# A change to a kernel

A Trainium2 kernel in raw Bass. Each change is traced through the code before it is run; then its result is given, and at the end why.

## The inputs

The reference program's inputs, by name, type and shape:

~~~text
L0_attn_hidden_states: float32 [2, 1024, 512]
L0_attn_Wq: float32 [384, 512]
L0_attn_Wk: float32 [384, 512]
L0_attn_Wv: float32 [384, 512]
L0_attn_Wo: float32 [512, 384]
L0_attn_Wb: float32 [6, 512]
L0_attn_Wa: float32 [6, 512]
L0_attn_Wg: float32 [384, 512]
L0_attn_conv_q: float32 [384, 4]
L0_attn_conv_k: float32 [384, 4]
L0_attn_conv_v: float32 [384, 4]
L0_attn_o_norm_w: float32 [64]
L0_attn_A_log: float32 [6]
L0_attn_dt_bias: float32 [6]
L0_ffn_gate_W_packed: int32 [4096, 256]
L0_ffn_gate_scales: float32 [4096, 16]
L0_ffn_up_W_packed: int32 [4096, 256]
L0_ffn_up_scales: float32 [4096, 16]
L0_ffn_down_W_packed: int32 [512, 2048]
L0_ffn_down_scales: float32 [512, 128]
L1_attn_wq_d: float32 [512, 64]
L1_attn_wkv_d: float32 [512, 64]
L1_attn_wq_u: float32 [64, 256]
L1_attn_wk_u: float32 [64, 256]
L1_attn_wv_u: float32 [64, 512]
L1_attn_wo: float32 [512, 512]
L1_ffn_w_gate: float32 [512, 2048]
L1_ffn_w_up: float32 [512, 2048]
L1_ffn_w_down: float32 [2048, 512]
~~~

## The kernel

This version passes the check below. Parts that the changes do not touch are left out, as marked.

~~~python
from contextlib import ExitStack
import numpy as np
import concourse.bass as bass
from concourse import mybir
F32 = mybir.dt.float32
F32R = mybir.dt.float32r
F16 = mybir.dt.float16
BF16 = mybir.dt.bfloat16
I32 = mybir.dt.int32
ALU = mybir.AluOpType
ACT = mybir.ActivationFunctionType
AX = mybir.AxisListType
P = 128
BATCH, SEQ, DIM = 2, 1024, 512
TOKENS = BATCH * SEQ
TILES = TOKENS // P
KT = DIM // P
TB = 512
# ... lines 19 to 21 left out
class Scope:
    def __init__(self, nc, prefix):
        self.nc, self.prefix, self.stack, self.sems = nc, prefix, ExitStack(), []
# ... lines 25 to 32 left out
    def sb(self, name, shape, dt=F32):
        return self.stack.enter_context(self.nc.sbuf_tensor(f"{self.prefix}_{name}", shape, dt))
    def ps(self, name, shape, dt=F32):
        return self.stack.enter_context(self.nc.psum_tensor(f"{self.prefix}_{name}", shape, dt))
    def sem(self, name):
        self.sems.append(self.nc.alloc_semaphore(name=f"{self.prefix}_{name}"))
        return self.sems[-1]
    def block(self):
        return self.stack.enter_context(self.nc.Block())
def matmul3(pe, out, w_hi, w_lo, x_hi, x_lo, start, stop):
    pe.matmul(out, w_hi, x_hi, start=start, stop=False)
    pe.matmul(out, w_hi, x_lo, start=False, stop=False)
    return pe.matmul(out, w_lo, x_hi, start=False, stop=stop)
# ... lines 46 to 55 left out
        normed = s.sb("normed", [P, 2, DIM])
        turned = [s.ps(f"turned{b}", [P, KT, P]) for b in range(2)]
        stats_done, moments, rstd_done = s.sem("stats_done"), s.sem("moments"), s.sem("rstd_done")
        const_ready = s.sem("const_ready")
        normed_done, turned_done = s.sem("normed_done"), s.sem("turned_done")
        hi_done, lo_done = s.sem("hi_done"), s.sem("lo_done")
        block = s.block()
        @block.gpsimd
        def _(pool):
            pool.memset(power[:], -0.5).then_inc(const_ready, 1)
            pool.wait_ge(const_ready, 1)
            pool.wait_ge(moments, 7)
            pool.tensor_tensor(rstd[:], var[:], power[:], ALU.pow).then_inc(rstd_done, 1)
# ... lines 69 to 90 left out
            def low(i, b):
                dve.wait_ge(hi_done, i + 1)
                cols = bass.ts(i, P)
                dve.tensor_tensor(feat_lo[:, :, cols], turned[b][:], feat_hi[:, :, cols].bitcast(F32),
                                  ALU.subtract).then_inc(lo_done, 1)
# ... lines 96 to 101 left out
        def _(pe):
            pe.sem_inc(turned_done, 2)
            with pe.Fori(0, TILES // 2) as i:
                for b in range(2):
                    pe.wait_ge(normed_done, 2 * i + b + 1)
                    pe.wait_ge(lo_done, 2 * i + b + 1)
                    for kt in range(KT):
                        last = pe.transpose(turned[b][:, kt, :], normed[:, b, feature_tiles(kt)], ident[:])
                    last.then_inc(turned_done, 1)
        @block.scalar
        def _(act):
            with act.Fori(0, TILES // 2) as i:
                for b in range(2):
                    act.wait_ge(turned_done, 2 * i + b + 3)
                    act.copy(feat_hi[:, :, bass.ts(2 * i + b, P)], turned[b][:]).then_inc(hi_done, 1)
# ... lines 117 to 124 left out
        scale = s.sb("scale", [P, FP4_COLS])
        bits = s.sb("bits", [P, FP4_COLS], I32)
# ... lines 127 to 136 left out
        loaded = s.sem("loaded")
# ... lines 138 to 143 left out
        block = s.block()
# ... lines 145 to 286 left out
            def body(it, last):
                for t in range(STEPS):
                    n = STEPS * it + t
                    if not (last and t == STEPS - 1):
                        nxt = t + 1
                        gate_up(n + 1, 2 * it + nxt // BLOCKS, (nxt // BLOCKS) % 2, nxt % BLOCKS)
                    down(n, t // BLOCKS, t)
# ... lines 294 to 298 left out
KEY = HEADS0 * HEAD_DIM0
CT = KEY // P
CHUNK = P
CHUNKS = SEQ // CHUNK
BH = BATCH * HEADS0
# ... lines 304 to 310 left out
    return np.ascontiguousarray(np.stack([np.asarray(m, np.float32) for m in out], 1))
# ... lines 312 to 322 left out
        arrived = s.sem("arrived")
# ... lines 324 to 327 left out
        block = s.block()
        @block.sync
        def _(sp):
            sp.dma_start(taps[:], conv_w.rearrange("p i t -> p (i t)")).then_inc(arrived, 16)
            for tile in range(CT):
                for q in range(3):
                    if tile:
                        sp.wait_ge(w_lo_done, 3 * (tile - 1) + q + 1)
                    sp.dma_start(w32[q][:], w_qkv[tile, q]).then_inc(arrived_w[q], 16)
        @block.gpsimd
        def _(pool):
            pool.memset(padded[:, :, 0:CONV - 1], 0.0).then_inc(zeroed, 1)
# ... lines 340 to 414 left out
        rows = s.sb("rows", [P, KEY + 2 * HEADS0])
# ... lines 416 to 420 left out
        arrived = s.sem("arrived")
# ... lines 422 to 425 left out
        block = s.block()
        @block.sync
        def _(sp):
            sp.dma_start(w32[:], w_gate.rearrange("k p n -> p k n")).then_inc(arrived, 16)
            sp.dma_start(rows[:], head_rows.partition_broadcast(P)).then_inc(arrived, 16)
        @block.gpsimd
        def _(pool):
            with pool.Fori(0, TILES // 2) as i:
                for b in range(2):
                    pool.wait_ge(product_done, 2 * i + b + 1)
                    cols = bass.ts(2 * i + b, P)
                    pool.tensor_copy(tile_hi[:, b], feat_hi[:, :, cols]).then_inc(tiled, 1)
                    pool.tensor_copy(tile_lo[:, b], feat_lo[:, :, cols]).then_inc(tiled, 1)
# ... lines 439 to 499 left out
def delta_rule(nc, stream, ident, mask, hidden, qkv, beta, decay, w_out):
    with Scope(nc, "dr") as s:
# ... lines 502 to 519 left out
        att = s.sb("att", [P, BH, P])
# ... lines 521 to 528 left out
        arrived, residual_in = s.sem("arrived"), s.sem("residual_in")
# ... lines 530 to 532 left out
        turned, sums_done, dlog_done, fm_turned, kk_done, qk_done, t0_turned = (
            s.sem(x) for x in ("turned", "sums_done", "dlog_done", "fm_turned", "kk_done", "qk_done", "t0_turned"))
        y_ps, z_ps, w_ps, u_ps, o_ps, state_ps, o_turned, out_ps = (
            s.sem(x) for x in ("y_ps", "z_ps", "w_ps", "u_ps", "o_ps", "state_ps", "o_turned", "out_ps"))
# ... lines 537 to 539 left out
        summed, normed, scaled, small, a_done, att_done, tt_done, y_done, t_done = (
            s.sem(x) for x in ("summed", "normed", "scaled", "small", "a_done", "att_done", "tt_done", "y_done", "t_done"))
# ... lines 542 to 544 left out
        block = s.block()
# ... lines 546 to 566 left out
        def _(sp):
            sp.dma_start(w32, w_out.rearrange("(k p) n -> p k n", p=P)).then_inc(arrived, 16)
            with sp.Fori(0, CHUNKS) as c:
                for b in range(BATCH):
                    sp.wait_ge(gated, 2 * c + b + 1)
                    rows = hidden[bass.ds((b * CHUNKS + c) * P, P), :]
                    sp.dma_start(stream[:, tile_of(b, c), :], rows).then_inc(residual_in, 16)
# ... lines 574 to 639 left out
        def _(dve):
# ... lines 641 to 644 left out
            with dve.Fori(0, CHUNKS) as c:
# ... lines 646 to 724 left out
                for b in range(BATCH):
                    dve.wait_ge(out_ps, 2 * c + b + 1)
                    row = stream[:, tile_of(b, c), :]
                    bank = banks[(7, 0)[b]][:].rearrange("p (o n) -> p o n", o=1)
                    dve.tensor_tensor(row, row, bank, ALU.add).then_inc(written, 1)
        @block.tensor
        def _(pe):
            pe.wait_ge(w_lo_done, 1)
            pe.wait_ge(const_done, 2)
            with pe.Fori(0, CHUNKS) as c:
# ... lines 735 to 761 left out
                for kind, done in ((0, kk_done), (1, qk_done)):
                    pe.wait_ge(fm_done, 6 * c + 6)
                    for i in (0, 1, 2, 3, 4, 5, 6, 7, 8, 10, 9, 11):
                        b, h = divmod(i, HEADS0)
                        bank, col = (i % 2, i // 2) if i < 8 else (2, i - 8)
# ... lines 767 to 780 left out
                for level in range(LEVELS):
# ... lines 782 to 793 left out
                    for f in range(FOURS):
                        pe.wait_ge(y_done, FOURS * (LEVELS * c + level) + f + 1)
                        for j in range(4):
                            i = 4 * f + j
                            cols = slice(j * P, (j + 1) * P)
# ... lines 799 to 839 left out
                for b in range(BATCH):
# ... lines 841 to 844 left out
                    last.then_inc(out_ps, 1)
# ... lines 846 to 855 left out
HEADS1, HALF, HEAD_DIM1, LATENT = 16, 16, 32, 64
QUAD = 4
QUADS = HEADS1 // QUAD
QTILES = SEQ // P
STACK = 4 * HALF
def latents(nc, feat_hi, feat_lo, w_down, w_value, lat_hi, lat_lo, values):
    with Scope(nc, "lat") as s:
        wd32 = s.sb("wd32", [P, KT, P])
        wv32 = s.sb("wv32", [P, DIM])
        wd_hi, wd_lo = s.sb("wd_hi", [P, KT, P], F32R), s.sb("wd_lo", [P, KT, P], F32R)
        wv_hi, wv_lo = s.sb("wv_hi", [P, DIM], F32R), s.sb("wv_lo", [P, DIM], F32R)
        lat_ps = [s.ps(f"lat{b}", [P, TB]) for b in range(2)]
        val_ps = [s.ps(f"val{b}", [P, DIM]) for b in range(2)]
        arrived = s.sem("arrived")
        w_hi_done, w_lo_done = s.sem("w_hi_done"), s.sem("w_lo_done")
        lat_done, val_done = s.sem("lat_done"), s.sem("val_done")
        hi_done, lo_done = s.sem("hi_done"), s.sem("lo_done")
# ... lines 873 to 878 stand in the diff
            sp.dma_start(wv32[KV, :], w_value).then_inc(arrived, 16)
        @block.scalar
        def _(act):
            act.wait_ge(arrived, 32)
            act.copy(wd_hi[:], wd32[:]).then_inc(w_hi_done, 1)
            act.copy(wv_hi[KV, :], wv32[KV, :]).then_inc(w_hi_done, 1)
            for b in range(BLOCKS):
                act.wait_ge(lat_done, b + 1)
# ... lines 887 to 893 stand in the diff
            dve.wait_ge(w_hi_done, 2)
            dve.tensor_tensor(wd_lo[:], wd32[:], wd_hi[:].bitcast(F32), ALU.subtract).then_inc(w_lo_done, 1)
            dve.tensor_tensor(wv_lo[KV, :], wv32[KV, :], wv_hi[KV, :].bitcast(F32),
                              ALU.subtract).then_inc(w_lo_done, 1)
            for b in range(BLOCKS):
                dve.wait_ge(hi_done, b + 1)
                cols = slice(b * TB, (b + 1) * TB)
                dve.tensor_tensor(lat_lo[:, cols], lat_ps[b % 2][:], lat_hi[:, cols].bitcast(F32),
# ... lines 902 to 909 stand in the diff
            pe.wait_ge(w_lo_done, 2)
            for b in range(BLOCKS):
                if b >= 2:
                    pe.wait_ge(lo_done, b - 1)
                cols = slice(b * TB, (b + 1) * TB)
                for kt in range(KT):
                    last = matmul3(pe, lat_ps[b % 2][:], wd_hi[:, kt, :], wd_lo[:, kt, :],
                                   feat_hi[:, kt, cols], feat_lo[:, kt, cols], kt == 0, kt == KT - 1)
                last.then_inc(lat_done, 1)
            for i in range(TILES):
                if i % SUB == 0:
                    pe.wait_ge(lo_done, i // SUB + 1)
                if i >= 2:
                    pe.wait_ge(val_lo_done, i - 1)
# ... lines 924 to 1143 stand in the diff
        w32 = s.sb("w32", [P, kts, DIM])
        w_hi, w_lo = s.sb("w_hi", [P, kts, DIM], F32R), s.sb("w_lo", [P, kts, DIM], F32R)
        source = s.sb("source", [P, 2, width])
        x_hi, x_lo = s.sb("x_hi", [P, 2, kts, P], F32R), s.sb("x_lo", [P, 2, kts, P], F32R)
        turned = [s.ps(f"turned{b}", [P, kts, P]) for b in range(2)]
        out_ps = [s.ps(f"out{b}", [P, DIM]) for b in range(2)]
        arrived, w_hi_done, w_lo_done = s.sem("arrived"), s.sem("w_hi_done"), s.sem("w_lo_done")
        source_done, turned_done = s.sem("source_done"), s.sem("turned_done")
        hi_done, lo_done, out_done, added = (s.sem(x) for x in ("hi_done", "lo_done", "out_done", "added"))
        block = s.block()
        @block.sync
        def _(sp):
# ... lines 1156 to 1165 stand in the diff
            act.copy(w_hi[:], w32[:]).then_inc(w_hi_done, 1)
            with act.Fori(0, TILES // 2) as i:
                for b in range(2):
                    act.wait_ge(turned_done, 2 * i + b + 3)
                    act.wait_ge(out_done, 2 * i + b + 1)
                    act.copy(x_hi[:, b], turned[b][:]).then_inc(hi_done, 1)
        @block.vector
        def _(dve):
            dve.wait_ge(w_hi_done, 1)
            dve.tensor_tensor(w_lo[:], w32[:], w_hi[:].bitcast(F32), ALU.subtract).then_inc(w_lo_done, 1)
            dve.sem_inc(lo_done, 2)
            dve.sem_inc(added, 2)
            with dve.Fori(0, TILES // 2) as i:
                for b in range(2):
                    dve.wait_ge(hi_done, 2 * i + b + 1)
                    dve.tensor_tensor(x_lo[:, b], turned[b][:], x_hi[:, b].bitcast(F32),
                                      ALU.subtract).then_inc(lo_done, 1)
                for b in range(2):
                    dve.wait_ge(out_done, 2 * i + b + 3)
                    tile = stream[:, bass.ds(2 * i + b, 1), :]
                    dve.tensor_tensor(tile, tile, out_ps[b][:], ALU.add).then_inc(added, 1)
        @block.tensor
        def _(pe):
            pe.sem_inc(turned_done, 2)
            pe.sem_inc(out_done, 2)
            pe.wait_ge(w_lo_done, 1)
            with pe.Fori(0, TILES // 2) as i:
                for b in range(2):
                    pe.wait_ge(source_done, 2 * i + b + 1)
                    pe.wait_ge(lo_done, 2 * i + b + 1)
                    for k in range(kts):
                        last = pe.transpose(turned[b][:, k, :], source[:, b, k * P:(k + 1) * P], ident[:])
                    last.then_inc(turned_done, 1)
                for b in range(2):
                    pe.wait_ge(lo_done, 2 * i + b + 3)
                    pe.wait_ge(added, 2 * i + b + 1)
                    for k in range(kts):
                        last = matmul3(pe, out_ps[b][:], x_hi[:, b, k, :], x_lo[:, b, k, :],
# ... lines 1204 to 1220 stand in the diff
def sparse_feed_forward(nc, stream, feat_hi, feat_lo, weights):
    with Scope(nc, "sp") as s:
        WIDE = 4 * DIM
        staged = [s.sb(f"staged{b}", [P, WIDE]) for b in range(2)]
        w_hi = [s.sb(f"w_hi{q}", [P, WIDE], F32R) for q in range(3)]
        w_lo = [s.sb(f"w_lo{q}", [P, WIDE], F32R) for q in range(3)]
        silu = s.sb("silu", [P, 2, TB])
        hidden = s.sb("hidden", [P, 4, TB])
        size = s.sb("size", [P, 4, TB])
        beats = s.sb("beats", [P, 6, TB], BF16)
        wins = s.sb("wins", [P, 4, TB], BF16)
        h_hi = s.sb("h_hi", [P, 4, TB], F32R)
        h_lo = s.sb("h_lo", [P, 4, TB], F32R)
        gate_ps = [s.ps(f"gate{b}", [P, TB]) for b in range(2)]
        up_ps = [s.ps(f"up{b}", [P, TB]) for b in range(2)]
        down_ps = [s.ps(f"down{b}", [P, DIM]) for b in range(SUB)]
        arrived = [s.sem(f"arrived{q}") for q in range(3)]
# ... lines 1238 to 1243 left out
        block = s.block()
        @block.sync
        def _(sp):
            def load(group, part, slot):
                sp.dma_start(staged[slot][:], weights[bass.ds(group, 1), part, :, :]
                             .rearrange("g p c -> (g p) c")).then_inc(arrived[part], 16)
# ... lines 1250 to 1261 left out
        def _(dve):
# ... lines 1263 to 1269 left out
            def add(n, tb):
# ... lines 1271 to 1274 left out
            def body(g, first, last):
# ... lines 1276 to 1318 left out
        def _(act):
# ... lines 1320 to 1323 left out
            def body(g, last):
# ... lines 1325 to 1351 left out
        def _(pe):
            pe.sem_inc(down_done, SUB)
            def gate_up(n, g, tb):
                pe.wait_ge(w_hi_done, 3 * g + 2)
                pe.wait_ge(w_lo_done, 3 * g + 2)
                cols = slice(tb * TB, (tb + 1) * TB)
# ... lines 1358 to 1380 left out
            def body(g, last):
                for tb in range(BLOCKS):
                    n = BLOCKS * g + tb
                    nxt = tb + 1
                    if not (last and nxt == BLOCKS):
                        gate_up(n + 1, g + nxt // BLOCKS, nxt % BLOCKS)
                    down(n, g, tb)
# ... lines 1388 to 1394 left out
        stream = s.sb("stream", [P, TILES, DIM])
        ident = s.sb("ident", [P, P])
        arrived, stored = s.sem("arrived"), s.sem("stored")
# ... lines 1398 to 1401 left out
                def _(sp):
                    sp.dma_start(stream[:], hidden.rearrange("(i p) d -> p i d", p=P)).then_inc(arrived, 16)
                    sp.dma_start(ident[:], ident_in).then_inc(arrived, 16)
                    sp.dma_start(mask[:], masks_in).then_inc(arrived, 16)
                    sp.wait_ge(arrived, 48)
# ... lines 1407 to 1418 left out
            def _(sp):
                sp.dma_start(out.rearrange("(i p) d -> p i d", p=P), stream[:]).then_inc(stored, 16)
                sp.wait_ge(stored, 16)
def rotary_tables():
    inverse = (1.0 / 10000.0 ** (np.arange(0, HALF, 2, dtype=np.float32) / HALF)).astype(np.float32)
# ... lines 1424 to 1453 left out
        at = slice(side * LATENT, (side + 1) * LATENT)
        for which, cols in enumerate((w, w[..., swapped])):
# ... lines 1456 to 1486 left out
~~~

## The check

Each version is built for the chip and then run in the instruction-level simulator with its race detector on. The run must end, and the outputs must be finite and agree with the reference within bounds. A version can fail by a data race, a semaphore race, a deadlock, NaN or inf, wrong values, a read of memory that it has not written, or a refusal by the build. The simulator fills memory that was never written with NaN and refuses most reads of bytes that still belong to an earlier tile.

## Change 1, to the kernel above

~~~diff
--- before.py
+++ after.py
@@ -873,6 +873,9 @@
         val_hi_done, val_lo_done = s.sem("val_hi_done"), s.sem("val_lo_done")
         block = s.block()
         KV = slice(LATENT, 2 * LATENT)
+        def values_of(i, half):
+            b, tile = divmod(i, QTILES)
+            return values[:, QUADS * b:QUADS * (b + 1), tile, :, half * HEAD_DIM1:(half + 1) * HEAD_DIM1]
         @block.sync
         def _(sp):
             sp.dma_start(wd32[:], w_down.rearrange("(k p) n -> p k n", p=P)).then_inc(arrived, 16)
@@ -887,7 +890,7 @@
                 act.copy(lat_hi[:, b * TB:(b + 1) * TB], lat_ps[b % 2][:]).then_inc(hi_done, 1)
             for i in range(TILES):
                 act.wait_ge(val_done, i + 1)
-                act.copy(values[:, i, :, 0, :], val_ps[i % 2][:].rearrange("p (h d) -> p h d", h=HEADS1))\
+                act.copy(values_of(i, 0), val_ps[i % 2][:].rearrange("p (q h d) -> p q h d", q=QUADS, h=QUAD))\
                    .then_inc(val_hi_done, 1)
         @block.vector
         def _(dve):
@@ -902,8 +905,8 @@
                                   ALU.subtract).then_inc(lo_done, 1)
             for i in range(TILES):
                 dve.wait_ge(val_hi_done, i + 1)
-                dve.tensor_tensor(values[:, i, :, 1, :], val_ps[i % 2][:].rearrange("p (h d) -> p h d", h=HEADS1),
-                                  values[:, i, :, 0, :].bitcast(F32), ALU.subtract).then_inc(val_lo_done, 1)
+                dve.tensor_tensor(values_of(i, 1), val_ps[i % 2][:].rearrange("p (q h d) -> p q h d", q=QUADS, h=QUAD),
+                                  values_of(i, 0).bitcast(F32), ALU.subtract).then_inc(val_lo_done, 1)
         @block.tensor
         def _(pe):
             pe.wait_ge(w_hi_done, 2)
@@ -924,220 +927,327 @@
                 cols = slice(i * P, (i + 1) * P)
                 matmul3(pe, val_ps[i % 2][:], lat_hi[KV, cols], lat_lo[KV, cols], wv_hi[KV, :], wv_lo[KV, :],
                         True, True).then_inc(val_done, 1)
-def softmax_heads(nc, ident, lat_hi, lat_lo, values, w_up, cos_sin, mixed):
-    with Scope(nc, "att") as s:
-        wu32 = s.sb("wu32", [P, 2 * P])
-        wu_hi, wu_lo = s.sb("wu_hi", [P, 2 * P], F32R), s.sb("wu_lo", [P, 2 * P], F32R)
+def rotated_heads(nc, lat_hi, lat_lo, w_up, cos_sin, rotated):
+    with Scope(nc, "rot") as s:
+        wu32 = s.sb("wu32", [P, QUADS, 2 * P])
+        wu_hi, wu_lo = s.sb("wu_hi", [P, QUADS, 2 * P], F32R), s.sb("wu_lo", [P, QUADS, 2 * P], F32R)
         tables = s.sb("tables", [P, 2, SEQ])
-        rot_hi, rot_lo = s.sb("rot_hi", [P, SEQ], F32R), s.sb("rot_lo", [P, SEQ], F32R)
-        q_stack = [s.sb(f"q_stack{b}", [P, SEQ], F32R) for b in range(2)]
-        k_stack = [s.sb(f"k_stack{b}", [P, SEQ], F32R) for b in range(2)]
-        head_values = s.sb("head_values", [P, 2, QTILES, 2 * HEAD_DIM1], F32R)
-        probs = s.sb("probs", [P, 2, SEQ])
-        part = probs
-        rot = part[:, 0, :]
-        pt_hi, pt_lo = s.sb("pt_hi", [P, 2, QTILES, P], F32R), s.sb("pt_lo", [P, 2, QTILES, P], F32R)
-        neg_max, total, inverse = s.sb("neg_max", [P, 4]), s.sb("total", [P, 4]), s.sb("inverse", [P, 4])
-        high_part = s.sb("high_part", [P, 2, HEAD_DIM1])
-        scores = [s.ps(f"scores{b}", [P, 2, TB]) for b in range(2)]
-        turned = [s.ps(f"turned{b}", [P, 4, P]) for b in range(2)]
-        out_ps = [s.ps(f"out{b}", [P, 2 * HEAD_DIM1]) for b in range(2)]
-        arrived = s.sem("arrived")
-        quad_arrived = s.sem("quad_arrived")
-        wu_hi_done, wu_lo_done = s.sem("wu_hi_done"), s.sem("wu_lo_done")
+        part = s.sb("part", [P, 2, SEQ])
+        rot = s.sb("rot", [P, 2, SEQ])
+        rot_hi, rot_lo = s.sb("rot_hi", [P, 2, SEQ], F32R), s.sb("rot_lo", [P, 2, SEQ], F32R)
+        product = [s.ps(f"product{b}", [P, 2, TB]) for b in range(4)]
+        arrived, wu_hi_done, wu_lo_done = s.sem("arrived"), s.sem("wu_hi_done"), s.sem("wu_lo_done")
         proj_done, part_done, rot_done = s.sem("proj_done"), s.sem("part_done"), s.sem("rot_done")
         rot_hi_done, rot_lo_done = s.sem("rot_hi_done"), s.sem("rot_lo_done")
-        stacked = [s.sem(f"stacked{b}") for b in range(2)]
-        score_done, max_done, exp_done = s.sem("score_done"), s.sem("max_done"), s.sem("exp_done")
-        turned_done, hi_done, lo_done = s.sem("turned_done"), s.sem("hi_done"), s.sem("lo_done")
-        out_done, inverse_done, high_part_done, normed = (s.sem(x) for x in ("out_done", "inverse_done", "high_part_done", "normed"))
-        values_ready = s.sem("values_ready")
+        stored = [s.sem(f"stored{x}") for x in range(2)]
         block = s.block()
-        TPI = QUAD * QTILES
-        STACK_DMAS = 2 * 2 * 4
         def passes(engine, body):
             with engine.Fori(0, BATCH) as b:
-                with engine.Fori(0, QUADS) as quad:
+                for quad in range(QUADS):
                     body(QUADS * b + quad, b, quad)
         @block.sync
         def _(sp):
+            sp.dma_start(wu32[:], w_up.rearrange("q p n -> p q n")).then_inc(arrived, 16)
             sp.dma_start(tables[:], cos_sin).then_inc(arrived, 16)
-            sp.sem_inc(stacked[1], 16 * STACK_DMAS)
-            def stack(n, pair):
-                for j in (2 * pair, 2 * pair + 1):
-                    for m in range(4):
-                        rows = slice((j % 2) * STACK + m * HALF, (j % 2) * STACK + (m + 1) * HALF)
-                        for first, dst, low in ((0, q_stack[pair], m >= 2), (LATENT, k_stack[pair], m % 2)):
-                            src = (rot_lo if low else rot_hi)[first + j * HALF:first + (j + 1) * HALF, :]
-                            sp.dma_start(dst[rows, :].bitcast(F32), src.bitcast(F32)).then_inc(stacked[pair], 16)
+            for x in range(2):
+                sp.sem_inc(stored[x], 32)
+            for n in range(BATCH * QUADS):
+                for which, half, done in ((0, rot_hi, rot_hi_done), (1, rot_lo, rot_lo_done)):
+                    sp.wait_ge(done, n + 1)
+                    sp.dma_start(rotated[n, which], half[:, n % 2, :].bitcast(F32)).then_inc(stored[n % 2], 16)
+            for x in range(2):
+                sp.wait_ge(stored[x], 32 * BATCH * QUADS // 2 + 32)
+        @block.tensor
+        def _(pe):
+            pe.sem_inc(proj_done, 4)
+            pe.wait_ge(wu_lo_done, 1)
             def body(n, b, quad):
-                sp.wait_ge(wu_lo_done, n + 1)
-                sp.dma_start(wu32[:], w_up[bass.ds(quad, 1), :, :].rearrange("q p n -> (q p) n")).then_inc(quad_arrived, 16)
-                sp.wait_ge(rot_lo_done, n + 1)
-                sp.wait_ge(score_done, TPI * n + TPI // 2)
-                stack(n, 0)
-                sp.wait_ge(score_done, TPI * n + TPI)
-                stack(n, 1)
-            passes(sp, body)
+                for x in range(2):
+                    pe.wait_ge(part_done, 2 * n + x + 1)
+                    bank = product[2 * (quad % 2) + x]
+                    for half in range(2):
+                        cols = bass.ds(b * SEQ + half * TB, TB)
+                        last = matmul3(pe, bank[:, half, :], wu_hi[:, quad, x * P:(x + 1) * P],
+                                       wu_lo[:, quad, x * P:(x + 1) * P], lat_hi[:, cols], lat_lo[:, cols], True, True)
+                    last.then_inc(proj_done, 1)
+            passes(pe, body)
+        @block.vector
+        def _(dve):
+            dve.wait_ge(wu_hi_done, 1)
+            dve.tensor_tensor(wu_lo[:], wu32[:], wu_hi[:].bitcast(F32), ALU.subtract).then_inc(wu_lo_done, 1)
+            dve.sem_inc(part_done, 4)
+            def body(n, b, quad):
+                for x in range(2):
+                    dve.wait_ge(proj_done, 2 * n + x + 5)
+                    dve.wait_ge(rot_done, n + 1)
+                    dve.tensor_tensor(part[:, x, :], product[2 * (quad % 2) + x][:].rearrange("p a t -> p (a t)"),
+                                      tables[:, x, :], ALU.mult).then_inc(part_done, 1)
+                dve.wait_ge(rot_hi_done, n + 1)
+                dve.tensor_tensor(rot_lo[:, quad % 2, :], rot[:, quad % 2, :], rot_hi[:, quad % 2, :].bitcast(F32),
+                                  ALU.subtract).then_inc(rot_lo_done, 1)
+            passes(dve, body)
         @block.gpsimd
         def _(pool):
+            pool.sem_inc(rot_done, 1)
             def body(n, b, quad):
-                for j in range(QUAD):
-                    pool.wait_ge(out_done, TPI * n + QTILES * (j + 1))
-                    src = values[:, bass.ts(b, QTILES), bass.ds(QUAD * quad + j, 1), :, :]
-                    pool.tensor_copy(head_values[:, j % 2, :, :].rearrange("p t (a d) -> p t a d", a=2),
-                                     src.rearrange("p t h a d -> p t (h a) d")).then_inc(values_ready, 1)
+                pool.wait_ge(part_done, 2 * n + 6)
+                pool.wait_ge(stored[quad % 2], 32 * (QUADS // 2 * b + quad // 2) + 32)
+                pool.tensor_tensor(rot[:, quad % 2, :], part[:, 0, :], part[:, 1, :], ALU.add).then_inc(rot_done, 1)
             passes(pool, body)
         @block.scalar
         def _(act):
+            act.wait_ge(arrived, 32)
+            act.copy(wu_hi[:], wu32[:]).then_inc(wu_hi_done, 1)
+            def body(n, b, quad):
+                act.wait_ge(rot_done, n + 2)
+                act.copy(rot_hi[:, quad % 2, :], rot[:, quad % 2, :]).then_inc(rot_hi_done, 1)
+            passes(act, body)
+OUT_ROWS = 2 * HEAD_DIM1 + 1
+OUT_COLS = OUT_ROWS + 1
+LOW_POOL = 640
+AHEAD = QTILES + 2
+def softmax_heads(nc, ident, values, rotated, mixed):
+    with Scope(nc, "att") as s:
+        q_stack = [s.sb(f"q_stack{j}", [P, SEQ], F32R) for j in range(QUAD)]
+        k_stack = [s.sb(f"k_stack{j}", [P, SEQ], F32R) for j in range(QUAD)]
+        top = [s.sb(f"top{b}", [P, STACK + QTILES]) for b in range(2)]
+        head_values = s.sb("head_values", [P, 2, QTILES, OUT_COLS], F32R)
+        probs = s.sb("probs", [P, 2, SEQ])
+        p_hi, p_lo = s.sb("p_hi", [P, 2, SEQ], F32R), s.sb("p_lo", [P, 2, SEQ], F32R)
+        out_t = s.sb("out_t", [P, 2, TB])
+        inverse = s.sb("inverse", [P, QTILES])
+        parts = s.sb("parts", [P, 2, QTILES, HEAD_DIM1])
+        q_scores, k_scores = s.ps("q_scores", [P, 2, TB]), s.ps("k_scores", [P, 2, TB])
+        out_ps = [s.ps(f"out{b}", [P, TB]) for b in range(2)]
+        turned = s.ps("turned", [P, 2, TB])
+        loaded = [s.sem(f"loaded{j}") for j in range(QUAD)]
+        ones_done = s.sem("ones_done")
+        a_done, max_done, top_turned, top_done = (s.sem(x) for x in ("a_done", "max_done", "top_turned", "top_done"))
+        b_done, exp_done, hi_done, lo_dve, lo_pool = (s.sem(x) for x in ("b_done", "exp_done", "hi_done", "lo_dve", "lo_pool"))
+        values_ready, out_done, copied_act, copied_dve = (s.sem(x) for x in ("values_ready", "out_done", "copied_act", "copied_dve"))
+        out_turned, inverse_done, parts_done, mixed_done = (s.sem(x) for x in ("out_turned", "inverse_done", "parts_done", "mixed_done"))
+        block = s.block()
+        PASSES = BATCH * QUADS
+        T = QTILES
+        TOP = slice(STACK, STACK + T)
+        def passes(engine, body):
+            body(0, True, False)
+            with engine.Fori(1, PASSES - 1) as n:
+                body(n, False, False)
+            body(PASSES - 1, False, True)
+        @block.sync
+        def _(sp):
+            for n in range(PASSES):
+                for j in range(QUAD):
+                    if n:
+                        sp.wait_ge(b_done, T * (QUAD * (n - 1) + j + 1))
+                    for first, dst, which, copies in ((0, q_stack[j], 0, 0), (0, q_stack[j], 1, 0),
+                                                      (LATENT, k_stack[j], 0, P * SEQ), (LATENT, k_stack[j], 1, P * SEQ)):
+                        at = rotated[n, 0 if copies else which, first + HALF * j:first + HALF * (j + 1), :]
+                        src = bass.AP(tensor=at.tensor, offset=at.offset, ap=[[copies, 2], [SEQ, HALF], [1, SEQ]])
+                        rows = slice(which * STACK // 2, (which + 1) * STACK // 2)
+                        sp.dma_start(dst[rows, :].bitcast(F32), src).then_inc(loaded[j], 16)
+        @block.gpsimd
+        def _(pool):
+            def values_of(n, j, buffer):
+                pool.tensor_copy(head_values[:, buffer, :, 0:2 * HEAD_DIM1],
+                                 values[:, bass.ds(n, 1), :, j, :].rearrange("p o t d -> p (o t) d"))\
+                    .then_inc(values_ready, 1)
+            def low(n, j, t):
+                at = T * (QUAD * n + j) + t
+                pool.wait_ge(hi_done, at + 1)
+                pool.tensor_tensor(p_lo[:, t % 2, 0:LOW_POOL], probs[:, t % 2, 0:LOW_POOL],
+                                   p_hi[:, t % 2, 0:LOW_POOL].bitcast(F32), ALU.subtract).then_inc(lo_pool, 1)
+            def add_parts(n, j):
+                g = QUAD * n + j
+                pool.wait_ge(parts_done, 2 * g + 2)
+                dst = mixed[:, bass.ds(n, 1), :, HEAD_DIM1 * j:HEAD_DIM1 * (j + 1)].rearrange("p o t d -> p (o t) d")
+                pool.tensor_tensor(dst, parts[:, 0], parts[:, 1], ALU.add).then_inc(mixed_done, 1)
+            def body(n, first, last):
+                for j in range(QUAD):
+                    g = QUAD * n + j
+                    for t in range(T):
+                        low(n, j, t)
+                        if t == 1 and not (last and j == QUAD - 1):
+                            if not (first and j == 0):
+                                pool.wait_ge(out_done, T * g)
+                            values_of(n + (j + 1) // QUAD, (j + 1) % QUAD, (j + 1) % 2)
+                        if t == 4 and not (first and j == 0):
+                            add_parts(n + (j - 1) // QUAD, (j - 1) % QUAD)
+            values_of(0, 0, 0)
+            passes(pool, body)
+            add_parts(PASSES - 1, QUAD - 1)
+        @block.scalar
+        def _(act):
             act.preload_act_table(ACT.Exp)
-            act.sem_inc(exp_done, 4)
-            def weights(n, quad):
-                act.wait_ge(proj_done, 2 * n + 2)
-                act.wait_ge(quad_arrived, 16 * n + 16)
-                act.copy(wu_hi[:], wu32[:]).then_inc(wu_hi_done, 1)
-            def exps(n, t):
-                at = TPI * n + t
-                act.wait_ge(max_done, at + 1)
-                act.wait_ge(turned_done, 2 * (at + 1))
-                act.wait_ge(inverse_done, at + 1)
-                act.activation(probs[:, t % 2, :], scores[t % 2][:], ACT.Exp, bias=neg_max[:, t % 4:t % 4 + 1],
-                               accum_out=total[:, t % 4:t % 4 + 1]).then_inc(exp_done, 1)
-            def highs(n, t):
-                at = TPI * n + t
-                act.wait_ge(out_done, at + QTILES * 2 - 1)
-                for half in range(2):
-                    act.wait_ge(turned_done, 2 * at + half + 5)
-                    act.copy(pt_hi[:, t % 2, 4 * half:4 * half + 4, :], turned[half][:]).then_inc(hi_done, 1)
-            def body(n, b, quad):
-                weights(n, quad)
-                act.wait_ge(rot_done, n + 1)
-                act.wait_ge(stacked[1], 16 * STACK_DMAS * (n + 1))
-                act.copy(rot_hi[:], rot).then_inc(rot_hi_done, 1)
-                for t in range(TPI):
-                    exps(n, t)
-                    if t:
-                        highs(n, t - 1)
-                highs(n, TPI - 1)
+            def copy_out(g, first):
+                act.wait_ge(out_done, T * (g + 1))
+                if not first:
+                    act.wait_ge(out_turned, g)
+                act.copy(out_t[0:OUT_COLS, 0, :], out_ps[0][0:OUT_COLS, :]).then_inc(copied_act, 1)
+            def body(n, first, last):
+                for j in range(QUAD):
+                    g = QUAD * n + j
+                    for t in range(T):
+                        at = T * g + t
+                        early = first and j == 0
+                        act.wait_ge(b_done, at + 1)
+                        if not (early and t < 2):
+                            act.wait_ge(lo_dve, at - 1)
+                            act.wait_ge(lo_pool, at - 1)
+                        act.activation(probs[:, t % 2, :], k_scores[:], ACT.Exp).then_inc(exp_done, 1)
+                        if t == 1 and not early:
+                            copy_out(g - 1, first and j == 1)
+                        act.wait_ge(exp_done, at + 1)
+                        if not (early and t < 2):
+                            act.wait_ge(out_done, at - 1)
+                        act.copy(p_hi[:, t % 2, :], probs[:, t % 2, :]).then_inc(hi_done, 1)
             passes(act, body)
+            copy_out(QUAD * PASSES - 1, False)
         @block.vector
         def _(dve):
-            dve.sem_inc(inverse_done, 4)
-            dve.sem_inc(lo_done, 2)
-            dve.sem_inc(normed, 2)
-            def maxima(n, t):
-                at = TPI * n + t
-                dve.wait_ge(score_done, at + TPI + 1)
-                dve.wait_ge(exp_done, at + 1)
-                dve.tensor_reduce(neg_max[:, t % 4:t % 4 + 1], scores[t % 2][:], AX.XY, ALU.max,
+            for b in range(2):
+                dve.memset(top[b][:], 0.0).then_inc(ones_done, 1)
+            for j in range(QUAD):
+                dve.memset(k_stack[j][TOP, :], 1.0).then_inc(ones_done, 1)
+            dve.memset(head_values[:, :, :, 2 * HEAD_DIM1:], 1.0).then_inc(ones_done, 1)
+            dve.wait_ge(ones_done, 2)
+            def maximum(g, buffer, t, first):
+                if t == 0 and not first:
+                    dve.wait_ge(top_turned, g - 1)
+                dve.wait_ge(a_done, T * g + t + 1)
+                dve.tensor_reduce(top[buffer][:, STACK + t:STACK + t + 1], q_scores[:], AX.XY, ALU.max,
                                   negate=True).then_inc(max_done, 1)
-            def lows(n, t):
-                at = TPI * n + t
-                for half in range(2):
-                    dve.wait_ge(hi_done, 2 * at + half + 1)
-                    dve.tensor_tensor(pt_lo[:, t % 2, 4 * half:4 * half + 4, :], turned[half][:],
-                                      pt_hi[:, t % 2, 4 * half:4 * half + 4, :].bitcast(F32),
-                                      ALU.subtract).then_inc(lo_done, 1)
-                dve.wait_ge(exp_done, at + 5)
-                dve.reciprocal(inverse[:, t % 4:t % 4 + 1], total[:, t % 4:t % 4 + 1]).then_inc(inverse_done, 1)
-            def normalise_out(n, b, quad, t):
-                at = TPI * n + t
-                dve.wait_ge(out_done, at + 2 * QTILES + 1)
-                dve.wait_ge(inverse_done, at + 5)
-                dve.wait_ge(normed, at + 1)
-                scale = inverse[:, t % 4:t % 4 + 1]
-                dve.tensor_scalar(high_part[:, t % 2, :], out_ps[t % 2][:, 0:HEAD_DIM1], scale, None,
-                                  ALU.mult).then_inc(high_part_done, 1)
-                dve.wait_ge(high_part_done, at + 1)
-                j, tile = t // QTILES, t % QTILES
-                dst = mixed[:, bass.ds(QTILES * b + tile, 1), bass.ds(P * quad + HEAD_DIM1 * j, HEAD_DIM1)]
-                dve.scalar_tensor_tensor(out=dst, in0=out_ps[t % 2][:, HEAD_DIM1:], scalar=scale,
-                                         in1=high_part[:, t % 2, :], op0=ALU.mult, op1=ALU.add).then_inc(normed, 1)
-            def body(n, b, quad):
-                dve.wait_ge(wu_hi_done, n + 1)
-                dve.tensor_tensor(wu_lo[:], wu32[:], wu_hi[:].bitcast(F32),
-                                  ALU.subtract).then_inc(wu_lo_done, 1)
+            def spread_top(g, j):
+                dve.wait_ge(top_turned, g + 1)
+                tile = turned[TOP, 0, 0:P].unsqueeze(1).broadcast_to([T, T, P])
+                own = ident[TOP, TOP].unsqueeze(2).broadcast_to([T, T, P])
+                dve.tensor_tensor(q_stack[j][TOP, :].rearrange("r (t q) -> r t q", t=T), tile, own,
+                                  ALU.mult).then_inc(top_done, 1)
+            def low(at, buffer):
+                dve.wait_ge(hi_done, at + 1)
+                dve.tensor_tensor(p_lo[:, buffer, LOW_POOL:], probs[:, buffer, LOW_POOL:],
+                                  p_hi[:, buffer, LOW_POOL:].bitcast(F32), ALU.subtract).then_inc(lo_dve, 1)
+            def copy_out(g, first):
+                dve.wait_ge(out_done, T * (g + 1))
+                if not first:
+                    dve.wait_ge(out_turned, g)
+                dve.tensor_copy(out_t[0:OUT_COLS, 1, :], out_ps[1][0:OUT_COLS, :]).then_inc(copied_dve, 1)
+            def normalise_out(g, first):
+                dve.wait_ge(out_turned, g + 1)
+                out = turned[:, :, 0:T // 2 * OUT_COLS].rearrange("p a (t d) -> p a t d", d=OUT_COLS)
+                by_tile = "p (a t) d -> p a t d"
+                if not first:
+                    dve.wait_ge(parts_done, 2 * g)
+                    dve.wait_ge(mixed_done, g)
+                dve.reciprocal(inverse[:].rearrange("p (a t) -> p a t", a=2), out[:, :, :, OUT_ROWS - 1])\
+                   .then_inc(inverse_done, 1)
+                dve.wait_ge(inverse_done, g + 1)
+                spread = inverse[:].unsqueeze(2).broadcast_to([P, T, HEAD_DIM1]).rearrange(by_tile, a=2)
                 for x in range(2):
-                    dve.wait_ge(proj_done, 2 * n + x + 3)
-                    dve.tensor_tensor(part[:, x, :], scores[x][:].rearrange("p a t -> p (a t)"), tables[:, x, :],
-                                      ALU.mult).then_inc(part_done, 1)
-                dve.wait_ge(part_done, 2 * n + 2)
-                dve.tensor_tensor(rot, part[:, 0, :], part[:, 1, :], ALU.add).then_inc(rot_done, 1)
-                dve.wait_ge(rot_hi_done, n + 1)
-                dve.tensor_tensor(rot_lo[:], rot, rot_hi[:].bitcast(F32), ALU.subtract).then_inc(rot_lo_done, 1)
-                maxima(n, 0)
-                for t in range(TPI):
-                    if t + 1 < TPI:
-                        maxima(n, t + 1)
-                    if t:
-                        lows(n, t - 1)
-                    if t >= 2:
-                        normalise_out(n, b, quad, t - 2)
-                lows(n, TPI - 1)
-                normalise_out(n, b, quad, TPI - 2)
-                normalise_out(n, b, quad, TPI - 1)
-            dve.sem_inc(wu_lo_done, 1)
-            dve.wait_ge(arrived, 16)
+                    dve.tensor_tensor(parts[:, x].rearrange(by_tile, a=2),
+                                      out[:, :, :, HEAD_DIM1 * x:HEAD_DIM1 * (x + 1)], spread,
+                                      ALU.mult).then_inc(parts_done, 1)
+            def body(n, first, last):
+                for j in range(QUAD):
+                    g = QUAD * n + j
+                    early = first and j == 0
+                    for t in range(T):
+                        if not (early and t == 0):
+                            low(T * g + t - 1, (t - 1) % 2)
+                        ahead, tile = divmod(t + AHEAD, T)
+                        if t == 1 and not early:
+                            copy_out(g - 1, first and j == 1)
+                        if not (last and j + ahead >= QUAD):
+                            maximum(g + ahead, (j + ahead) % 2, tile, first and j + ahead < 2)
+                        if t == 3 and not early:
+                            normalise_out(g - 1, first and j == 1)
+                        if t == 6 and not (last and j == QUAD - 1):
+                            spread_top(g + 1, (j + 1) % QUAD)
+            for t in range(T):
+                maximum(0, 0, t, True)
+            spread_top(0, 0)
+            for t in range(AHEAD - T):
+                maximum(1, 1, t, True)
             passes(dve, body)
+            low(T * QUAD * PASSES - 1, 1)
+            copy_out(QUAD * PASSES - 1, False)
+            normalise_out(QUAD * PASSES - 1, False)
         @block.tensor
         def _(pe):
-            pe.sem_inc(score_done, TPI)
-            pe.sem_inc(out_done, 2 * QTILES)
-            pe.sem_inc(turned_done, 4)
-            pe.sem_inc(proj_done, 2)
-            def score(n, t):
-                at = TPI * n + t
-                j, tile = t // QTILES, t % QTILES
-                if t % (2 * QTILES) == 0:
-                    pair = j // 2
-                    pe.wait_ge(stacked[pair], 16 * STACK_DMAS * (n + 1 + pair))
-                if t >= 2:
-                    pe.wait_ge(exp_done, at + 3)
-                rows = slice((j % 2) * STACK, (j % 2 + 1) * STACK)
+            pe.wait_ge(ones_done, 2 + QUAD + 1)
+            def query_scores(g, n, j, t, first):
+                if t == 0:
+                    pe.wait_ge(loaded[j], 64 * (n + 1))
+                if not (first and t == 0):
+                    pe.wait_ge(max_done, T * g + t)
                 for half in range(2):
-                    last = pe.matmul(scores[t % 2][:, half, :], q_stack[j // 2][rows, tile * P:(tile + 1) * P],
-                                     k_stack[j // 2][rows, half * TB:(half + 1) * TB], start=True, stop=True)
-                last.then_inc(score_done, 1)
-            def turn(n, t):
-                at = TPI * n + t
-                pe.wait_ge(exp_done, at + 5)
+                    last = pe.matmul(q_scores[:, half, :], q_stack[j][0:STACK, t * P:(t + 1) * P],
+                                     k_stack[j][0:STACK, half * TB:(half + 1) * TB], start=True, stop=True)
+                last.then_inc(a_done, 1)
+            def turn_top(g, buffer, first):
+                pe.wait_ge(max_done, T * (g + 1))
+                if not first:
+                    pe.wait_ge(parts_done, 2 * (g - 1))
+                pe.transpose(turned[0:STACK + T, 0, 0:P], top[buffer][:], ident[:]).then_inc(top_turned, 1)
+            def key_scores(g, j, t, first):
+                if t == 0:
+                    pe.wait_ge(top_done, g + 1)
+                if not (first and t == 0):
+                    pe.wait_ge(exp_done, T * g + t)
                 for half in range(2):
-                    pe.wait_ge(lo_done, 2 * at + half + 1)
-                    for k in range(4):
-                        at_key = (4 * half + k) * P
-                        last = pe.transpose(turned[half][:, k, :], probs[:, t % 2, at_key:at_key + P], ident[:])
-                    last.then_inc(turned_done, 1)
-            def output(n, t):
-                at = TPI * n + t
-                j = t // QTILES
-                if t % QTILES == 0:
-                    pe.wait_ge(values_ready, QUAD * n + j + 1)
-                pe.wait_ge(lo_done, 2 * at + 4)
-                pe.wait_ge(normed, at + 1)
-                for k in range(QTILES):
-                    for half in (pt_hi, pt_lo):
-                        last = pe.matmul(out_ps[t % 2][:], half[:, t % 2, k, :], head_values[:, j % 2, k, :],
-                                         start=(k == 0 and half is pt_hi), stop=(k == QTILES - 1 and half is pt_lo))
+                    last = pe.matmul(k_scores[:, half, :], k_stack[j][0:STACK + T, t * P:(t + 1) * P],
+                                     q_stack[j][0:STACK + T, half * TB:(half + 1) * TB], start=True, stop=True)
+                last.then_inc(b_done, 1)
+            def output(g, buffer, t, first):
+                at = T * g + t
+                if t == 0:
+                    pe.wait_ge(values_ready, g + 1)
+                    if not first:
+                        pe.wait_ge(copied_act, g)
+                        pe.wait_ge(copied_dve, g)
+                pe.wait_ge(hi_done, at + 1)
+                pe.wait_ge(lo_dve, at + 1)
+                pe.wait_ge(lo_pool, at + 1)
+                for which, part in enumerate((p_hi, p_lo)):
+                    for half in range(2):
+                        last = pe.matmul(out_ps[half][0:OUT_COLS, :], head_values[:, buffer, t, :],
+                                         part[:, t % 2, half * TB:(half + 1) * TB],
+                                         start=(t == 0 and which == 0), stop=(t == T - 1 and which == 1))
                 last.then_inc(out_done, 1)
-            def body(n, b, quad):
-                pe.wait_ge(wu_lo_done, n + 2)
-                for x in range(2):
-                    for half in range(2):
-                        cols = bass.ds(b * SEQ + half * TB, TB)
-                        last = matmul3(pe, scores[x][:, half, :], wu_hi[:, x * P:(x + 1) * P],
-                                       wu_lo[:, x * P:(x + 1) * P], lat_hi[:, cols], lat_lo[:, cols], True, True)
-                    last.then_inc(proj_done, 1)
-                pe.wait_ge(part_done, 2 * n + 2)
-                score(n, 0)
-                score(n, 1)
-                for t in range(TPI):
-                    if t + 2 < TPI:
-                        score(n, t + 2)
-                    turn(n, t)
-                    if t:
-                        output(n, t - 1)
-                output(n, TPI - 1)
+            def turn_out(g):
+                pe.wait_ge(copied_act, g + 1)
+                pe.wait_ge(copied_dve, g + 1)
+                for t in range(T):
+                    half, at = divmod(t, T // 2)
+                    last = pe.transpose(turned[:, half, at * OUT_COLS:(at + 1) * OUT_COLS],
+                                        out_t[0:OUT_COLS, half, at * P:(at + 1) * P], ident[0:OUT_COLS, 0:OUT_COLS])
+                last.then_inc(out_turned, 1)
+            def body(n, first, last):
+                for j in range(QUAD):
+                    g = QUAD * n + j
+                    early = first and j == 0
+                    for t in range(T):
+                        ahead, tile = divmod(t + AHEAD, T)
+                        if not (last and j + ahead >= QUAD):
+                            query_scores(g + ahead, n + (j + ahead) // QUAD, (j + ahead) % QUAD, tile, False)
+                        if t == 6 and not (last and j == QUAD - 1):
+                            turn_top(g + 1, (j + 1) % 2, early)
+                        if not (last and j == QUAD - 1 and t == T - 1):
+                            key_scores(g + (t + 1) // T, (j + (t + 1) // T) % QUAD, (t + 1) % T, False)
+                        if not (early and t == 0):
+                            output(g + (t - 1) // T, (j + (t - 1) // T) % 2, (t - 1) % T, early)
+                        if t == 2 and not early:
+                            turn_out(g - 1)
+            for t in range(T):
+                query_scores(0, 0, 0, t, True)
+            turn_top(0, 0, True)
+            for t in range(AHEAD - T):
+                query_scores(1, 0, 1, t, False)
+            key_scores(0, 0, 0, True)
             passes(pe, body)
+            output(QUAD * PASSES - 1, 1, T - 1, False)
+            turn_out(QUAD * PASSES - 1)
 def project_out(nc, prefix, stream, ident, mixed, w_out, width):
     kts = width // P
     with Scope(nc, prefix) as s:
@@ -1156,10 +1266,14 @@
             sp.dma_start(w32[:], w_out.rearrange("(k p) n -> p k n", p=P)).then_inc(arrived, 16)
         @block.gpsimd
         def _(pool):
-            with pool.Fori(0, TILES // 2) as i:
-                for b in range(2):
-                    pool.wait_ge(turned_done, 2 * i + b + 1)
-                    pool.tensor_copy(source[:, b, :], mixed[:, bass.ds(2 * i + b, 1), :]).then_inc(source_done, 1)
+            with pool.Fori(0, BATCH) as sequence:
+                with pool.Fori(0, QTILES // 2) as pair:
+                    for b in range(2):
+                        tile = 2 * pair + b
+                        pool.wait_ge(turned_done, QTILES * sequence + tile + 1)
+                        src = mixed[:, bass.ts(sequence, QUADS), bass.ds(tile, 1), :].rearrange("p q o d -> p (q o) d")
+                        pool.tensor_copy(source[:, b, :].rearrange("p (q d) -> p q d", q=QUADS), src)\
+                            .then_inc(source_done, 1)
         @block.scalar
         def _(act):
             act.wait_ge(arrived, 16)
@@ -1204,17 +1318,19 @@
                                        w_hi[:, k, :], w_lo[:, k, :], k == 0, k == kts - 1)
                     last.then_inc(out_done, 1)
 def latent_attention(nc, stream, ident, w_down, w_value, w_up, cos_sin, w_out):
+    rotated = nc.dram_tensor("rotated", (BATCH * QUADS, 2, P, SEQ), F32).ap()
     with Scope(nc, "la") as keep:
-        lat_hi, lat_lo = keep.sb("lat_hi", [P, TOKENS], F32R), keep.sb("lat_lo", [P, TOKENS], F32R)
-        with Scope(nc, "lav") as kv:
-            values = kv.sb("values", [P, TILES, HEADS1, 2, HEAD_DIM1], F32R)
+        values = keep.sb("values", [P, BATCH * QUADS, QTILES, QUAD, 2 * HEAD_DIM1], F32R)
+        with Scope(nc, "lal") as l:
+            lat_hi, lat_lo = l.sb("lat_hi", [P, TOKENS], F32R), l.sb("lat_lo", [P, TOKENS], F32R)
             with Scope(nc, "laf") as f:
                 feat_hi, feat_lo = f.sb("feat_hi", [P, KT, TOKENS], F32R), f.sb("feat_lo", [P, KT, TOKENS], F32R)
                 normalise(nc, "n1a", stream, ident, feat_hi, feat_lo, feature_tiles_plain)
                 latents(nc, feat_hi, feat_lo, w_down, w_value, lat_hi, lat_lo, values)
-            mixed = kv.sb("mixed", [P, TILES, DIM])
-            softmax_heads(nc, ident, lat_hi, lat_lo, values, w_up, cos_sin, mixed)
-            project_out(nc, "po1", stream, ident, mixed, w_out, DIM)
+            rotated_heads(nc, lat_hi, lat_lo, w_up, cos_sin, rotated)
+        mixed = keep.sb("mixed", [P, BATCH * QUADS, QTILES, QUAD * HEAD_DIM1])
+        softmax_heads(nc, ident, values, rotated, mixed)
+        project_out(nc, "po1", stream, ident, mixed, w_out, DIM)
 SPARSE_HIDDEN = 2048
 SPARSE_GROUP = 4 * P
 SPARSE_GROUPS = SPARSE_HIDDEN // SPARSE_GROUP
~~~

### Trace

1. Hunks in order.
- `latents`: adds `values_of(i, half)`. The ACT and DVE value writes go to `values` laid out as [P, 8, 8, 4, 64].
- `rotated_heads` (new): four two-bank `product` tensors, double `rot`, `rot_hi`, `rot_lo`, semaphores `stored[0..1]`, output to DRAM `rotated`.
- `softmax_heads` (rewritten): four `q_stack`/`k_stack`, `top`, single `q_scores`, `k_scores`, `turned`, two `out_ps`, and 20-odd semaphores.
- `project_out`: pool gathers `source` from the new `mixed` layout through nested loops.
- `latent_attention`: new scopes and the DRAM tensor.

2. Space. PSUM in `rotated_heads` is 4×2 = 8 banks. In `softmax_heads` it is 2+2+1+1+2 = 8 banks. In SBUF the softmax scope holds `stream` 32 KiB, `values` 64, `mixed` 32, stacks 32, `probs`/`p_hi`/`p_lo` 24, `head_values` 4.1, `out_t` 4, `parts` 2, `top` 0.6. That is about 195 KiB against the roughly 208 usable that the Trainium skill's SBUF page gives. The latents scope keeps its earlier sizes, and `rotated_heads` stands near 164 KiB. Space fits.

3. `values_of`. i=0 gives b=0, tile=0; i=9 gives b=1, tile=1; i=15 gives (1,7). The target is [P,4,4,32], and the source rearrange "(q h d)" is 4·4·32 = 512. The read back is `values[:, ds(n,1), :, j, :]` with n = 4b+quad, and head 4·quad+j matches. All 64 columns are written by the high and low halves.

4. `rotated_heads`, semaphore values. PE waits `part_done` ≥ 2n+x+1 with 4 preloaded, so part op 2(n-2)+x is complete, exactly the last reader of that bank. DVE waits `proj_done` 2n+x+5 against 4 preloaded, which is the matching product. `rot_done` ≥ n+1 with 1 preloaded means pool's add n-1 has read `part`. Pool waits `part_done` 2n+6, meaning both parts of n. ACT waits `rot_done` n+2. Every count lands on its producer.

5. Can `rot_hi` be overwritten under its DMA? For n=2, pool waits `stored[0]` ≥ 64: preload 32 plus both DMAs of n=0. ACT writes `rot_hi` only after that add. n=7 waits `stored[1]` ≥ 128 = 32 + 3·32. The next DMAs on that semaphore come later than the wait, so they cannot fill it. The ending `stored` wait is 32·4+32 = 160, the full count, so `rotated` is complete before it is read.

6. Stack DMAs. With `copies` 0, q rows 0:32 hold hi,hi and 32:64 hold lo,lo. With `copies` P·SEQ, k rows hold hi,lo,hi,lo. The product gives all four cross terms. Destination [32,1024] meets source [2,16,1024]; counts agree, and the destination keeps partitions in dim 0. Whether the builder wants equal ranks is not shown. The Trainium skill does not say; this stays a residual risk. Overwrite: `b_done` ≥ 8(4(n-1)+j+1) covers the last key score of that buffer, and its query scores are earlier on PE, where matmuls complete in program order (TensorE page).

7. Maximum path. `top` is zeroed fully, with columns 64:72 receiving the negated maxima. The transpose puts tile t at partition 64+t. `spread_top` multiplies by `ident[TOP, TOP]`, leaving row r nonzero only for query tile r, and `k_stack[TOP]` is 1.0. Eight rows thus add -max for each query. K=72 rows are all written: 64 by DMA, 8 by DVE. PE waits `ones_done` 7 = 2+4+1. Any rounding of the maximum cancels, since the ones columns sum the same probabilities.

8. Start of the softmax pipeline. PE and DVE alternate `a_done`/`max_done` up to 8, `turn_top(0)` follows, `spread_top(0,0)` sets `top_done` 1. Scores (1,0),(1,1) bring `max_done` to 10, then `key_scores(0)` gives `b_done` 1. In the body, t=0: `query_scores` tile 2 waits 10; `key_scores` 1 waits `exp_done` 1. At t=1, `output(0,0)` waits `values_ready` 1, `hi_done` 1, `lo_dve` 1, `lo_pool` 1; DVE gives `lo_dve` as its first act at t=1. No circle.

9. Middle group g. At t=1 ACT performs exp 1, then `copy_out(g-1)` on `out_done` 8g, which PE reached at its t=0. PE's `output(g,0)` waits `copied_act` g and `copied_dve` g; its `key_scores` 2 needs only exp 1, already ahead of the copy. PE turns at t=2, DVE normalises at t=3, pool adds at t=4 on `parts_done` 2g. The next normalisation waits `mixed_done`, protecting `parts`. At t=6 `query_scores(g+2,0)` needs `max_done` 8(g+2), reached by DVE at t=5; `loaded` depends on group g-2. At t=7 `key_scores(g+1,0)` waits `top_done` g+2. It advances.

10. Buffers reused by parity. Exp `at` waits both lows ≥ at-1, hence low at-2 has finished with `probs` and `p_hi`. `p_hi` copy waits `out_done` at-1. The two lows follow `hi_done` at+1, thereby inheriting that order for `p_lo`. `head_values` waits `out_done` 8g before replacing group g-1. `top` waits `top_turned` g-1. Each count names the last reader.

11. `turned` is shared. `turn_top(g+1)` waits `parts_done` 2g, after `normalise_out(g-1)`. `turn_out` follows `top_done` through `key_scores`. In the last group `turn_top` is skipped, so what orders `turn_out(31)` after `normalise_out(30)`? It waits `copied_dve` 32, whose copy stands later on DVE's strict FIFO; that queue's own later lows also fed `output`. Queue order alone would not suffice for a same-engine read after write, but this is a read finished before a later op's completion increment. That closes it, with dependence on in-order completion.

12. Operands. `head_values` is 66 columns, 64:66 set to one; `out_ps` 0:66; denominator column 64. `turned` reads 4·66 = 264 columns per bank, all written. GpSimd touches only SBUF. DVE instructions take one PSUM input. `memset` to F32R of 1.0 is exact, though builder acceptance is not shown.

13. Last pass and `project_out`. n=7 suppresses ahead work beyond j=3, and `output`, `copy_out`, `normalise_out`, `add_parts` finish group 31. The `source` wait is 8·sequence+tile+1, identical to the earlier sequence, and channel order quad·128+32j+d is kept.

14. Weighing. No race, missing write or cycle was found. The riskiest new access is the reuse of `turned` in the final group, closed by `pe.wait_ge(copied_dve, g + 1)`. The remaining doubts are the hand-built DMA pattern and the F32R memset at build time. The forecast is that the version passes.

Verdict before the run: it passes the check (chance of passing: 77 in 100).

### Result

The version was refused by the build.

~~~text
AssertionError: memset: ap has dtype dt.float32r, which MEMSET cannot write (the compiler back end fails NEFF generation with NCC_IXCG864, an ISA check); memset a float32 bitcast of the access pattern instead, ap.bitcast(dt.float32), which fills it with the constant's float32 bits (a float32r matmul truncates the low 12 mantissa bits of whatever the tile holds)
  line 1528, in four_sublayers: latent_attention(nc, stream, ident, w_down1, w_value1, w_up1, cos_sin, w_out1)
  line 1332, in latent_attention: softmax_heads(nc, ident, values, rotated, mixed)
  line 1107, in softmax_heads: @block.vector
  line 1112, in _: dve.memset(k_stack[j][TOP, :], 1.0).then_inc(ones_done, 1)
~~~

## Trying a fix

The message says that `memset` refuses an access pattern of dtype float32r. Its line 1112 is `dve.memset(k_stack[j][TOP, :], 1.0)`, which change 1 brought in. `k_stack` is declared `F32R`, and the slice keeps that dtype, so the build stops at the first j, while the vector block is being traced. The two `top` memsets before it pass because `top` is plain F32. Step 12 left this acceptance open. The memset of `head_values[:, :, :, 2 * HEAD_DIM1:]` two lines lower has the same slip and would be refused next. A repair can fill the same bytes through a float32 view and leave the tensors `F32R` for their matmuls and DMAs; the bitcast then belongs on the two memset operands, not on the declarations.

~~~diff
--- before.py
+++ after.py
@@ -1110,6 +1110,6 @@
                 dve.memset(top[b][:], 0.0).then_inc(ones_done, 1)
             for j in range(QUAD):
-                dve.memset(k_stack[j][TOP, :], 1.0).then_inc(ones_done, 1)
-            dve.memset(head_values[:, :, :, 2 * HEAD_DIM1:], 1.0).then_inc(ones_done, 1)
+                dve.memset(k_stack[j][TOP, :].bitcast(F32), 1.0).then_inc(ones_done, 1)
+            dve.memset(head_values[:, :, :, 2 * HEAD_DIM1:].bitcast(F32), 1.0).then_inc(ones_done, 1)
             dve.wait_ge(ones_done, 2)
             def maximum(g, buffer, t, first):
~~~

Both memsets now write float32, and 1.0 has zeros in its low 12 mantissa bits, so the float32r matmuls read it exactly. Shapes, bytes and the seven increments of `ones_done` stay. The patch adds no space and no order. What the refusal may have hidden is any later refusal by the build, of the hand-built source in the stack DMAs or of anything else, and any fault found only in the simulator. The counts traced hold, so a pass is likelier. Chance of passing: 77 in 100.

The patched version passed the check.

The run confirms that both float32 views build and that the version computes correctly in the simulator; it was not run on a chip. The patch cures the fault and gives up nothing. It also settles the stack DMAs' hand-built source, which the forecast doubted. No run tested the `head_values` edit alone. The cause puts that memset "two lines lower"; it is the very next line.

## Why change 1 failed

The deciding rule is a check at the `memset` call, for which the message cites an ISA check of the compiler back end: it goes by the dtype of the access pattern that the memset writes, and the constant does not enter it. Before the change, the lines that it replaced in `softmax_heads` held no memset at all. Their `F32R` tiles were filled by copies, by subtractions and by DMAs whose destination was already a float32 bitcast.

On a chip. The build refuses this version, so no program exists and nothing reaches a chip.

The trace in hindsight. Step 12 is where the trace slipped. It says "`memset` to F32R of 1.0 is exact, though builder acceptance is not shown", so it reached the right instruction and then let exactness of the value stand in for legality of the output dtype. Step 14 kept the doubt but still forecast a pass. Step 7 had already counted the 8 rows of `k_stack[TOP]` as written by DVE, which the build did not accept in that form.

No memset in the kernel's printed lines is seen to write an `F32R` tile, so nothing shown vouched for this form of operand. The other compute writes that the change makes to `F32R` tiles are copies, subtractions or, in `spread_top`, a product, and the stack DMA writes through `dst[rows, :].bitcast(F32)`. The printed `pool.memset(power[:], -0.5)` and the fill of `top` establish nothing for a float32r output.

The counts in steps 4, 5 and 8 to 10 hold, and so does the space in step 2. The hand-built `bass.AP` doubted in step 6 is untouched by the repair, and the patched version builds with it.

To carry over. When a change adds a memset, compare the dtype of the access pattern that it writes with what MEMSET can write: a float32r access pattern is refused whatever the constant. Fill it through a float32 bitcast of the same access pattern, which leaves the bytes, the semaphore counts and the matmul's dtype as they were, and look for the same form at every other memset of the change.
